# A change to a kernel

A Trainium2 kernel in raw Bass. Each change is traced through the code before it is run; then its result is given, and at the end why.

## The inputs

From the reference program:

~~~python
kernel_name = 'mk_prb_d1_jaxref_r4_622d3a'
~~~

The reference program's inputs, by name, type and shape:

~~~text
L0_attn_x: float32 [4, 2048, 512]
L0_attn_Wq: float32 [512, 512]
L0_attn_Wk: float32 [512, 128]
L0_attn_Wv: float32 [512, 128]
L0_attn_Wo: float32 [512, 512]
L0_ffn_gate_w: float32 [32, 512]
L0_ffn_w_gate_up: float32 [32, 512, 704]
L0_ffn_w_down: float32 [32, 352, 512]
L0_ffn_ws_gate_up: float32 [512, 1408]
L0_ffn_ws_down: float32 [704, 512]
~~~

## The kernel

This version passes the check below. Parts that the changes do not touch are left out, as marked.

~~~python
from contextlib import ExitStack
import concourse.bass as bass
from concourse import mybir
ALU = mybir.AluOpType
ACT = mybir.ActivationFunctionType
AX = mybir.AxisListType
F32 = mybir.dt.float32
F32R = mybir.dt.float32r
BF16 = mybir.dt.bfloat16
U32 = mybir.dt.uint32
ds = bass.ds
P = 128
B, S, D = 4, 2048, 512
T = B * S
NH, NKV, HD = 16, 4, 32
# ... lines 16 to 33 left out
BG = B * NKV
# ... lines 35 to 50 left out
def stage_a(nc, t, route):
    ctx = ExitStack()
    with ctx:
# ... lines 54 to 57 left out
        def sem(name):
            return ctx.enter_context(nc.semaphore(name))
# ... lines 60 to 65 left out
        before = sb("before", [P, P], BF16)
# ... lines 67 to 162 left out
        dve_pass, pe_pass, sp_pass, pool_pass = (sem(f"{e}_pass_a") for e in ("dve", "pe", "sp", "pool"))
# ... lines 164 to 195 left out
        def _(sp):
# ... lines 197 to 203 left out
            for n, (src, hi, lo, cols) in enumerate(pieces):
# ... lines 205 to 211 left out
            def body(c, nxt, nxt2):
                sp.wait_ge(ysb_done, c * NT + 2)
                sp.sem_inc(sp_pass, 1)
                sp.dma_start(y_sb[:], chunk(x_d, c)).then_inc(xr_in, 16)
                sp.wait_ge(qlo_done, c * (NKV + 1) + NKV + 1)
                sp.sem_inc(sp_pass, 1)
                sp.wait_ge(qhi_done, c * (NKV + 1) + NKV + 1)
                sp.sem_inc(sp_pass, 1)
# ... lines 220 to 224 left out
                sp.sem_inc(sp_pass, 1)
                sp.dma_start(chunk(v_d, c), v_t[:]).then_inc(qkv_out, 16)
                if nxt:
                    sp.wait_ge(ln_done, c * NT + 2 * NT)
                    sp.sem_inc(sp_pass, 1)
# ... lines 230 to 233 left out
                sp.sem_inc(sp_pass, 1)
                sp.dma_start(chunk(base_d, c), y_sb[:]).then_inc(y_out, 16)
                sp.wait_ge(y_out, c * 16 + 16)
                sp.sem_inc(sp_pass, 1)
            sp.wait_ge(w_lo_done, NPC)
            with sp.Fori(0, NC - 2) as c:
# ... lines 240 to 247 left out
        def _(pool):
            pool.wait_ge(tab_init, 48)
            with pool.Fori(0, NC - 1) as c:
                pool.wait_ge(slots_done, c + 1)
                pool.sem_inc(pool_pass, 1)
                store_entries(nc, pool, t, route)
                pool.wait_ge(tab_out, c * (16 * NT * TOPK) + 16 * NT * TOPK)
                pool.sem_inc(pool_pass, 1)
        @block.scalar
        def _(act):
# ... lines 258 to 302 left out
            with act.Fori(0, NC - 1) as c:
# ... lines 304 to 306 left out
        def _(dve):
# ... lines 308 to 333 left out
            def ln_variance(c):
                dve.wait_ge(x_free, c * NT + NT)
                dve.sem_inc(dve_pass, 1)
# ... lines 337 to 374 left out
            def body(c, nxt):
# ... lines 376 to 410 left out
                dve.sem_inc(dve_pass, 1)
# ... lines 412 to 414 left out
                dve.sem_inc(dve_pass, 1)
# ... lines 416 to 481 left out
            with dve.Fori(0, NC - 1) as c:
# ... lines 483 to 485 left out
        def _(pe):
# ... lines 487 to 516 left out
            def body(c, nxt):
                pe.wait_ge(xlo_done, c * KC + KC)
                for i, (col, width) in enumerate([(C_G, E), (C_V, P)] + [(C_Q + g * P, P) for g in range(NKV)] +
# ... lines 520 to 522 left out
                    if i == 1:
                        pe.wait_ge(l_done, c + 1)
                        pe.wait_ge(pos_read, 2 * c)
                        pe.sem_inc(pe_pass, 1)
# ... lines 527 to 570 left out
            with pe.Fori(0, NC - 1) as c:
# ... lines 572 to 591 left out
    def sem(name):
        return ctx.enter_context(nc.semaphore(name))
# ... lines 594 to 602 left out
def load_qk(sp, t, att, i, p, c):
# ... lines 604 to 613 left out
    for r, src in enumerate((qh, qh, ql)):
        sp.dma_start(qst[p][r * HD:(r + 1) * HD, :, cols].bitcast(F32),
                     src[:, cols].rearrange("(h d) s -> d h s", d=HD)).then_inc(qk_in[p][c], 16)
    for r, src in enumerate((kh, kl, kh)):
# ... lines 618 to 624 left out
def stage_m(nc, t, route, att):
    ctx = ExitStack()
    with ctx:
# ... lines 628 to 631 left out
        def sem(name):
            return ctx.enter_context(nc.semaphore(name))
# ... lines 634 to 664 left out
        dve_pass = sem("dve_pass_m")
# ... lines 666 to 762 left out
        def _(dve):
# ... lines 764 to 771 left out
            def reduce(n):
                h, qt, j, k0, w, wr, d = pieces[n]
                dve.wait_ge(m_done, n + 1)
                if d is None:
                    V.tensor_reduce(mx[:, h * NKT + qt, j:j + 1], mps[:, n % R, 0:wr], AX.X,
                                    ALU.max).then_inc(mred_done, 1)
                else:
                    dve.sem_inc(dve_pass, 1)
# ... lines 780 to 839 left out
            def down(n, k):
                q = n % NQ
                if k == 0:
                    pe.wait_ge(ht_read, n + 1)
                    if n:
                        pe.wait_ge(y_done, n)
                w = P if k < IC - 1 else IT
                last = M(yps[0:CAP, :], hidt[q % 2][0:w, k, :], wdn[q][0:w, k, :], start=(k == 0), stop=(k == IC - 1))
                if k == IC - 1:
                    last.then_inc(dn_done, 1)
            pe.wait_ge(init_v, 4)
            pe.wait_ge(cst_in, 32)
            for n in range(early):
                piece(n)
            rows(0)
            for e in range(E):
                todo = quota(e)
                for n in todo[:1]:
                    piece(n)
                if e:
                    turn_hidden(e - 1)
                gate(e)
                for n in todo[1:2]:
                    piece(n)
                up(e)
                for n in todo[2:3]:
                    piece(n)
                if e < E - 1:
                    rows(e + 1)
                for n in todo[3:4]:
                    piece(n)
                if e == TAIL:
                    pe.wait_ge(mred_done, NM + 1 + R)
                    TR(mps[0:MROW, NM % R, 0:P], neg[:], ident[:]).then_inc(m_done, 1)
                for k in range(IC):
                    if e:
                        down(e - 1, k)
                    for n in todo[4 + k:5 + k]:
                        piece(n)
                assert len(todo) <= 4 + IC
            turn_hidden(E - 1)
            for k in range(IC):
                down(E - 1, k)
def stage_b(nc, t, att):
    ctx = ExitStack()
    with ctx:
        def sb(name, shape, dt=F32):
            return ctx.enter_context(nc.sbuf_tensor(name, shape, dt))
        def ps(name, shape):
            return ctx.enter_context(nc.psum_tensor(name, shape, F32))
        def sem(name):
            return ctx.enter_context(nc.semaphore(name))
        def two(name, shape, dt=F32):
            return [sb(f"{name}{p}", shape, dt) for p in range(2)]
        LAG = 2
        RP = 16
        qst, kst, vst, mx, neg, negt, ident, bias = (
            att[n] for n in ("qst", "kst", "vst", "mx", "neg", "negt", "ident", "bias"))
        prb = sb("prb", [P, RP, 2, CH])
        psum2 = [two(f"psum2{g}", [P, 2, CH]) for g in range(2)]
        num = two("num", [P, CH])
        den = two("den", [P, CH])
        rden = two("rden", [P, CH])
        out = two("att", [P, CH])
        ones = sb("ones_b", [P, HD])
        sps = ps("sps", [P, R, CH])
        mps = ps("mps", [P, R, CH])
        ops = ps("ops", [P, CH])
        dps = ps("dps", [P, CH])
        init_v = sem("init_b")
        qk_in, v_in, c_in, c_done, m_done, mred_done = (
            att[n] for n in ("qk_in", "v_in", "c_in", "c_done", "m_done", "mred_done"))
        att_out = sem("att_out")
        s_done = sem("s_done")
        exp_done = sem("exp_done")
        sel_done = sem("sel_done")
        pv_done = sem("pv_done")
        add_done = sem("add_done")
        ones_done = sem("ones_done")
        num_done = sem("num_done")
# ... lines 920 to 926 stand in the diff
        steps = [(j, kt, r if r >= 0 else -1) for j, kt, r in steps]
# ... lines 928 to 934 stand in the diff
        NM = len(pieces)
        MI = NM + 1
        M1 = 37
        work = [1.0 * (CH - max(r, 0) * P) + (1.1 if steps[k - LAG][2] < 0 else 1.6) *
                (CH - max(steps[k - LAG][2], 0) * P) + CH for k, (j, kt, r) in enumerate(steps)][:M1]
        for k in range(M1):
            if any(k - LAG - 1 - part in lasts for part in range(NT)) or LAG <= k < LAG + NT:
                work[k] -= 400
        cost = [64 + piece[5] for piece in pieces]
        def upto(k):
            share = sum(work[:k]) / sum(work) * sum(cost)
            return sum(1 for n in range(NM) if sum(cost[:n + 1]) <= share + 1)
        first = [upto(k) for k in range(M1)] + [NM] * (NK - M1 + 1)
        def quota(k):
            return range(first[k], first[k + 1])
        MFIN = M1
        block = ctx.enter_context(nc.Block())
        @block.sync
        def _(sp):
            def store(i, p, j):
                b = i // 2
                g = 2 * (i % 2) + p
                a = t["att"]
# ... lines 958 to 978 stand in the diff
                for j in range(JC):
                    store(BG // 2 - 1, p, j)
        @block.gpsimd
# ... lines 982 to 990 stand in the diff
                    if k - LAG - NT - 1 in lasts:
                        normalize(bg, lasts.index(k - LAG - NT - 1))
                    if prev and k == LAG + NT:
                        normalize(bg - 1, JC - 1)
                    if steps[k][2] >= 0:
# ... lines 996 to 1002 stand in the diff
                    for gi, f in enumerate(fours):
                        G = bg * NF + gi
                        for pr in range(2):
# ... lines 1006 to 1029 stand in the diff
        def _(act):
            act.sem_inc(exp_done, R)
            act.sem_inc(num_done, 1)
            act.sem_inc(den_done, 1)
            def maxima(bg, p):
                act.wait_ge(m_done, bg * MI + MI)
                act.wait_ge(c_in, 16 * bg + 16)
                nc.scalar.activation(negt[:], mps[0:GROUP * NKT, NM % R, 0:P], ACT.Copy).then_inc(c_done, 1)
                act.wait_ge(c_done, bg + 2)
                act.dma_start(qst[p][R3:R3 + 1, :, :].bitcast(F32), negt[:].bitcast(F32)).then_inc(c_in, 16)
            def take_outputs(bg, j):
                act.wait_ge(pv_done, bg * NK + lasts[j] + 1 + 8)
                act.wait_ge(att_done, bg * JC + j + 1)
                nc.scalar.activation(num[j % 2][:], ops[:], ACT.Copy).then_inc(num_done, 1)
            def take_denominators(bg, j):
                nc.scalar.activation(den[j % 2][:], dps[:], ACT.Copy).then_inc(den_done, 1)
            def group(bg, p, nxt, prev=True):
                for k, (j, kt, r) in enumerate(steps):
                    q0 = max(r, 0) * P
                    if nxt and k == MFIN + 2:
                        maxima(bg + 1, 1 - p)
                    ended = []
                    if k - LAG - 1 in lasts:
                        ended = [(bg, lasts.index(k - LAG - 1))]
                    if prev and k == LAG:
                        ended = [(bg - 1, JC - 1)]
                    for chunk in ended:
                        take_outputs(*chunk)
                    act.wait_ge(pv_done, bg * NK + k + 1)
                    kk = k - RP // 2
                    gi = [n for n, f in enumerate(fours) if f <= kk % NK < f + 4]
                    if gi and (kk >= 0 or prev):
                        taken = (2, 2, 4, 6)[kk % NK - fours[gi[0]]]
                        act.wait_ge(add_done, ADDS * (bg * NF + gi[0] - (NF if kk < 0 else 0)) + taken)
                    for h in range(GROUP):
                        act.wait_ge(s_done, bg * NU + GROUP * k + h + 1)
                        nc.scalar.activation(prb[:, (2 * k + h // 2) % RP, h % 2, q0:CH],
                                             sps[:, (GROUP * k + h) % R, q0:CH], ACT.Exp, scale=SCALE).then_inc(exp_done, 1)
                        for chunk in ended:
                            if h == 1:
                                take_denominators(*chunk)
                if not nxt:
# ... lines 1072 to 1080 stand in the diff
            V = nc.vector
            V.memset(ones[:], 1.0).then_inc(init_v, 1)
# ... lines 1083 to 1090 stand in the diff
                else:
                    V.tensor_tensor_reduce(mps[:, n % R, 0:wr], mps[:, n % R, 0:wr], bias[:, CH - wr:CH], 1.0, LOWEST,
                                           ALU.add, ALU.max, mx[:, h * NKT + qt, j:j + 1]).then_inc(mred_done, 1)
            def negate(bg):
                dve.wait_ge(mred_done, bg * MI + NM + R)
                V.tensor_reduce(neg[:], mx[:], AX.X, ALU.max, negate=True).then_inc(mred_done, 1)
            def invert(bg, j, part):
                if part == 0:
                    dve.wait_ge(den_done, bg * JC + j + 2)
                cols = slice(part * P, (part + 1) * P)
                V.reciprocal(rden[j % 2][:, cols], den[j % 2][:, cols]).then_inc(rden_done, 1)
            def group(bg, p, nxt, prev=True):
                for k in range(NK):
                    if nxt:
                        for n in quota(k):
                            reduce(bg + 1, 1 - p, n)
                        if k == MFIN:
                            negate(bg + 1)
                    for part in range(NT):
                        if k - LAG - 1 - part in lasts:
                            invert(bg, lasts.index(k - LAG - 1 - part), part)
                        if prev and k == LAG + part:
                            invert(bg - 1, JC - 1, part)
                if not nxt:
# ... lines 1115 to 1123 stand in the diff
            M, TR = nc.tensor.matmul, nc.tensor.transpose
            def piece(bg, p, n):
                h, qt, j, k0, w, wr, d = pieces[n]
                if h == 0 and j == 0 and qt % NT == 0:
                    c = qt // NT
                    pe.wait_ge(qk_in[p][c], 96 * (bg // 2) + 96)
                if n < R and n % R == NM % R:
                    pe.wait_ge(c_done, bg + 1)
                elif n < R:
                    before = max(m for m in range(NM) if m % R == n)
                    pe.wait_ge(mred_done, bg * MI + before + 1 - MI + R)
                else:
                    pe.wait_ge(mred_done, bg * MI + n + 1)
                out = mps[:, n % R, :]
                M(out[:, 0:w], qst[p][0:R3, h, qt * P:(qt + 1) * P], kst[p][0:R3, k0:k0 + w],
# ... lines 1139 to 1145 stand in the diff
            pe.sem_inc(ones_done, 4)
            def scores(bg, p, k, h):
                j, kt, r = steps[k]
                q0 = min(max(r, 0) * P, CH - 2 * P)
                u = GROUP * k + h
                before = u - R if u >= R else max(m for m in range(NU) if m % R == u % R) - NU
                pe.wait_ge(exp_done, bg * NU + before + 1 + R)
                M(sps[:, u % R, q0:CH], kst[p][0:R3 + 1, kt * P:(kt + 1) * P],
                  qst[p][0:R3 + 1, h, j * CH + q0:(j + 1) * CH], start=True, stop=True).then_inc(s_done, 1)
            def output(bg, p, k):
                j, kt, r = steps[k]
                q0 = max(r, 0) * P
                pe.wait_ge(exp_done, bg * NU + GROUP * (k + 1) + R)
                if r >= 0:
                    pe.wait_ge(sel_done, bg * 2 * len(diag) + 2 * diag.index(k) + 2)
                if kt == 0:
                    pe.wait_ge(num_done, bg * JC + j + 1)
                if r == 0 and j <= 1:
                    pe.wait_ge(den_done, bg * JC + j + 1)
                for h in range(GROUP):
                    last = M(ops[HD * h:HD * (h + 1), q0:CH], vst[p][:, kt, :],
                             prb[:, (2 * k + h // 2) % RP, h % 2, q0:CH], start=(kt == 0), stop=(r == 3),
                             skip_group_check=True)
                if r >= 0:
                    for h in range(GROUP):
                        last = M(dps[HD * h:HD * (h + 1), q0:CH], ones[:],
                                 prb[:, (2 * k + h // 2) % RP, h % 2, q0:CH], start=(r == 0 and j <= 1),
                                 stop=(r == 3), skip_group_check=True)
                last.then_inc(pv_done, 1)
            def sum_of_four(bg, gi):
                j, kt, _ = steps[fours[gi]]
                opens = kt == 0 and j > 1
                if opens:
                    pe.wait_ge(den_done, bg * JC + j + 1)
                for pr in range(2):
                    pe.wait_ge(add_done, ADDS * (bg * NF + gi) + ADDS - 1 + pr)
                    for hh in range(2):
                        h = 2 * pr + hh
                        last = M(dps[HD * h:HD * (h + 1), :], ones[:], psum2[gi % 2][pr][:, hh, :],
                                 start=opens, stop=False, skip_group_check=True)
                    last.then_inc(ones_done, 1)
            def group(bg, p, nxt, prev=True):
                for k in range(NK):
                    todo = list(quota(k)) if nxt else []
                    for h in range(GROUP):
                        scores(bg, p, k, h)
                        for n in todo[h:h + 1]:
                            piece(bg + 1, 1 - p, n)
                    for gi, f in enumerate(fours):
                        if k == f + DUE:
                            sum_of_four(bg, gi)
                    if k >= LAG:
                        output(bg, p, k - LAG)
                    elif prev:
                        output(bg - 1, 1 - p, NK + k - LAG)
                    for n in todo[GROUP:]:
                        piece(bg + 1, 1 - p, n)
                    if nxt and k == MFIN:
                        turn(bg + 1, 1 - p)
                if not nxt:
                    for k in range(NK - LAG, NK):
                        output(bg, p, k)
            def ready(bg, p):
                pe.wait_ge(v_in[p], 16 * (bg // 2) + 16)
# ... lines 1210 to 1219 stand in the diff
    ctx = ExitStack()
    with ctx:
        def sb(name, shape, dt=F32):
            return ctx.enter_context(nc.sbuf_tensor(name, shape, dt))
        def sem(name):
            return ctx.enter_context(nc.semaphore(name))
        def two(name, shape, dt=F32):
            return [sb(f"{name}{p}", shape, dt) for p in range(2)]
        wo = sb("wo", [P, KC, D])
        wo_hi = sb("wo_hi", [P, KC, D], F32R)
        wo_lo = sb("wo_lo", [P, KC, D], F32R)
        a_in = two("a_in", [P, KC, CH])
        a_hi = two("a_hi", [P, KC, CH], F32R)
        a_lo = two("a_lo", [P, KC, CH], F32R)
        NQ = 4
        y = [sb(f"y_c{q}", [P, NT, D]) for q in range(NQ)]
        ops = ctx.enter_context(nc.psum_tensor("cps", [P, 8, D], F32))
        w_in = sem("wo_in")
        w_hi = sem("wo_hi_done")
        w_lo = sem("wo_lo_done")
        a_ld = [sem("a_ld0"), sem("a_ld1")]
        y_ld = [sem(f"y_ld{q}") for q in range(NQ)]
        hi_done = sem("a_hi_done")
        lo_done = sem("a_lo_done")
        o_done = sem("o_done")
        y_done = sem("yc_done")
        y_st = [sem(f"y_st{q}") for q in range(NQ)]
        sp_pass = sem("sp_pass_c")
        block = ctx.enter_context(nc.Block())
        def rows(ap, c):
            v = ap.rearrange("(c t p) d -> c p t d", p=P, t=NT)
            return v[c] if isinstance(c, int) else v[ds(c, 1)].rearrange("o p t d -> (o p) t d")
        def load_att(sp, c, p):
            a = t["att"]
            if isinstance(c, int):
                a = a[c // JC, :, :, (c % JC) * CH:(c % JC + 1) * CH].rearrange("g p s -> p g s")
            else:
                a = a[ds(c // JC, 1), :, :, ds((c % JC) * CH, CH)].rearrange("o g p s -> (o p) g s")
            sp.dma_start(a_in[p][:], a).then_inc(a_ld[p], 16)
        def load_base(sp, c, q):
            sp.dma_start(y[q][:], rows(t["base"][0:T, :], c)).then_inc(y_ld[q], 16)
        @block.sync
        def _(sp):
            def body(i, nxt):
                for q in range(NQ):
                    c = NQ * i + q
                    if nxt or q < NQ - 2:
                        sp.wait_ge(lo_done, c + 1)
                        sp.sem_inc(sp_pass, 1)
                        load_att(sp, c + 2, q % 2)
                    if nxt or q < NQ - 3:
                        sp.wait_ge(y_st[(q + 3) % NQ], 16 * i + 16)
                        sp.sem_inc(sp_pass, 1)
                        load_base(sp, c + 3, (q + 3) % NQ)
            sp.sem_inc(y_st[NQ - 1], 16)
            load_att(sp, 0, 0)
            sp.dma_start(wo[:], t["w_o"].rearrange("(k p) n -> p k n", p=P)).then_inc(w_in, 16)
            load_att(sp, 1, 1)
            for q in range(NQ - 1):
                load_base(sp, q, q)
            with sp.Fori(0, NC // NQ - 1) as i:
                body(i, True)
            body(NC // NQ - 1, False)
        @block.scalar
        def _(act):
            def high(i, q):
                p = q % 2
                act.wait_ge(a_ld[p], 32 * i + 16 * (q // 2) + 16)
                act.wait_ge(o_done, NT * (NQ * i + q + 1))
                nc.scalar.activation(a_hi[p][:], a_in[p][:], ACT.Copy).then_inc(hi_done, 1)
            def store(c, q):
                act.wait_ge(y_done, NT * (c + 1))
                act.dma_start(rows(t["out"], c), y[q][:]).then_inc(y_st[q], 16)
            def body(i, after=True):
                for q in range(NQ):
                    high(i, q)
                    if q or after:
                        store(NQ * i + q - 1, (q - 1) % NQ)
            act.wait_ge(w_in, 16)
            nc.scalar.activation(wo_hi[:], wo[:], ACT.Copy).then_inc(w_hi, 1)
            body(0, False)
            with act.Fori(0, NC // NQ - 1) as i:
# ... lines 1302 to 1306 left out
        def _(dve):
# ... lines 1308 to 1324 left out
            with dve.Fori(0, NC // NQ - 1) as i:
# ... lines 1326 to 1328 left out
        def _(pe):
            pe.sem_inc(o_done, 2 * NT)
            pe.wait_ge(w_lo, 1)
            with pe.Fori(0, NC // 2) as i:
# ... lines 1333 to 1390 left out
~~~

## The check

Each version is built for the chip and then run in the instruction-level simulator with its race detector on. The run must end, and the outputs must be finite and agree with the reference within bounds. A version can fail by a data race, a semaphore race, a deadlock, NaN or inf, wrong values, a read of memory that it has not written, or a refusal by the build. The simulator fills memory that was never written with NaN and refuses most reads of bytes that still belong to an earlier tile.

## Change 1, to the kernel above

~~~diff
--- before.py
+++ after.py
@@ -920,7 +920,6 @@
         den_done = sem("den_done")
         rden_done = sem("rden_done")
         att_done = sem("att_done")
-        pe_pass, sp_pass, pool_pass, dve_pass = (sem(f"{e}_pass_b") for e in ("pe", "sp", "pool", "dve"))
         steps = [(j, kt, kt - JC * j) for j in range(JC) for kt in range(JC * (j + 1))]
         NK = len(steps)
         NU = GROUP * NK
@@ -928,7 +927,7 @@
         fours = [n for n, (j, kt, r) in enumerate(steps) if r < 0 and kt % 4 == 0]
         NF = len(fours)
         ADDS = 6
-        DUE = 7
+        DUE = 9
         diag = [n for n, (j, kt, r) in enumerate(steps) if r >= 0]
         lasts = [n for n, (j, kt, r) in enumerate(steps) if r == 3]
         pieces = maxima_pieces()
@@ -958,21 +957,17 @@
                 a = a[b, g] if isinstance(i, int) else a[ds(b, 1), ds(g, 1)].rearrange("o u p s -> (o u p) s")
                 bg = 2 * i + p
                 sp.wait_ge(att_done, bg * JC + j + 3)
-                sp.sem_inc(sp_pass, 1)
                 sp.dma_start(a[:, j * CH:(j + 1) * CH], out[j % 2][:]).then_inc(att_out, 16)
                 sp.wait_ge(att_out, 16 * (bg * JC + j + 2))
-                sp.sem_inc(sp_pass, 1)
             sp.sem_inc(att_out, 16)
-            with sp.Fori(0, BG // 2 - 1) as i:
+            for i in range(BG // 2 - 1):
                 for p in range(2):
                     for j in range(JC - 1):
                         store(i, p, j)
                     for c in range(JC):
                         sp.wait_ge(s_done, (2 * i + p) * NU + GROUP * (lasts[-2] + 1 + NT * (c + 1)))
-                        sp.sem_inc(sp_pass, 1)
                         load_qk(sp, t, att, i + 1, p, c)
                     sp.wait_ge(pv_done, (2 * i + p) * NK + NK + 8)
-                    sp.sem_inc(sp_pass, 1)
                     load_v(sp, t, att, i + 1, p)
                     store(i, p, JC - 1)
             for p in range(2):
@@ -982,9 +977,7 @@
         def _(pool):
             def normalize(bg, j):
                 pool.wait_ge(rden_done, NT * (bg * JC + j + 1))
-                pool.sem_inc(pool_pass, 1)
                 pool.wait_ge(att_out, 16 * (bg * JC + j))
-                pool.sem_inc(pool_pass, 1)
                 nc.gpsimd.tensor_tensor(out[j % 2][:], num[j % 2][:], rden[j % 2][:], ALU.mult).then_inc(att_done, 1)
             def group(bg, prev):
                 for k in range(NK):
@@ -996,7 +989,6 @@
                         q0 = steps[k][2] * P
                         for pr in range(2):
                             pool.wait_ge(exp_done, bg * NU + GROUP * k + 2 * pr + 2 + R)
-                            pool.sem_inc(pool_pass, 1)
                             blk = prb[:, (2 * k + pr) % RP, :, q0:q0 + P]
                             nc.gpsimd.affine_select(out=blk, in_=blk, compare_op=ALU.is_ge, fill=0.0, base=0,
                                                     pattern=[[0, 2], [1, P]], channel_multiplier=-1).then_inc(sel_done, 1)
@@ -1006,24 +998,18 @@
                             acc4 = psum2[gi % 2][pr][:]
                             if k == f + 2:
                                 pool.wait_ge(exp_done, bg * NU + GROUP * (f + 1) + 2 * pr + 2 + R)
-                                pool.sem_inc(pool_pass, 1)
                                 pool.wait_ge(ones_done, 2 * G + pr + 1)
-                                pool.sem_inc(pool_pass, 1)
                                 nc.gpsimd.tensor_tensor(acc4, prb[:, (2 * f + pr) % RP],
                                                         prb[:, (2 * (f + 1) + pr) % RP], ALU.add).then_inc(add_done, 1)
                             elif k in (f + 3, f + 4):
                                 pool.wait_ge(exp_done, bg * NU + GROUP * (k - 1) + 2 * pr + 2 + R)
-                                pool.sem_inc(pool_pass, 1)
                                 pool.wait_ge(add_done, ADDS * G + 2 * (k - f - 3) + pr + 1)
-                                pool.sem_inc(pool_pass, 1)
                                 nc.gpsimd.tensor_tensor(acc4, acc4, prb[:, (2 * (k - 1) + pr) % RP],
                                                         ALU.add).then_inc(add_done, 1)
             pool.sem_inc(att_done, 2)
             group(0, False)
-            with pool.Fori(0, BG // 2 - 1) as i:
-                group(2 * i + 1, True)
-                group(2 * i + 2, True)
-            group(BG - 1, True)
+            for bg in range(1, BG):
+                group(bg, True)
             normalize(BG - 1, JC - 1)
             pool.wait_ge(att["y_out"], 16 * E)
         @block.scalar
@@ -1072,9 +1058,8 @@
                     take_outputs(bg, JC - 1)
                     take_denominators(bg, JC - 1)
             group(0, 0, True, prev=False)
-            with act.Fori(0, BG // 2 - 1) as i:
-                group(2 * i + 1, 1, True)
-                group(2 * i + 2, 0, True)
+            for bg in range(1, BG - 1):
+                group(bg, bg % 2, True)
             group(BG - 1, 1, False)
         @block.vector
         def _(dve):
@@ -1083,8 +1068,6 @@
             def reduce(bg, p, n):
                 h, qt, j, k0, w, wr, d = pieces[n]
                 dve.wait_ge(m_done, bg * MI + n + 1)
-                if d is not None:
-                    dve.sem_inc(dve_pass, 1)
                 if d is None:
                     V.tensor_reduce(mx[:, h * NKT + qt, j:j + 1], mps[:, n % R, 0:wr], AX.X,
                                     ALU.max).then_inc(mred_done, 1)
@@ -1115,9 +1098,8 @@
                     for part in range(NT):
                         invert(bg, JC - 1, part)
             group(0, 0, True, prev=False)
-            with dve.Fori(0, BG // 2 - 1) as i:
-                group(2 * i + 1, 1, True)
-                group(2 * i + 2, 0, True)
+            for bg in range(1, BG - 1):
+                group(bg, bg % 2, True)
             group(BG - 1, 1, False)
         @block.tensor
         def _(pe):
@@ -1139,7 +1121,6 @@
                   start=True, stop=True).then_inc(m_done, 1)
             def turn(bg, p):
                 pe.wait_ge(mred_done, bg * MI + MI + R)
-                pe.sem_inc(pe_pass, 1)
                 TR(mps[0:GROUP * NKT, NM % R, 0:P], neg[:], ident[:]).then_inc(m_done, 1)
             pe.wait_ge(init_v, 1)
             pe.sem_inc(pv_done, 8)
@@ -1210,10 +1191,9 @@
                 pe.wait_ge(c_in, 16 * bg + 32)
             ready(0, 0)
             group(0, 0, True, prev=False)
-            with pe.Fori(0, BG // 2 - 1) as i:
-                for bg, p in ((2 * i + 1, 1), (2 * i + 2, 0)):
-                    ready(bg, p)
-                    group(bg, p, True)
+            for bg in range(1, BG - 1):
+                ready(bg, bg % 2)
+                group(bg, bg % 2, True)
             ready(BG - 1, 1)
             group(BG - 1, 1, False)
 def stage_c(nc, t):
~~~

### Trace

1. Hunks in order.
 - Semaphores `pe_pass, sp_pass, pool_pass, dve_pass` are deleted.
 - `DUE` goes 7 to 9. It sets the PE step of `sum_of_four` (reads `psum2`, writes bank `dps`, increments `ones_done`).
 - SP: three `sem_inc(sp_pass, 1)` sites besides the load ones go, and `Fori` becomes a Python `range`. It touches `out`, `qst`, `kst`, `vst`.
 - Pool: the `pool_pass` increments go in `normalize`, the diagonal select and the four-adds. The loop becomes `for bg in range(1, BG)`.
 - ACT, DVE, PE: the pair loops become `for bg in range(1, BG - 1)` with `p = bg % 2`. `dve_pass` and `pe_pass` increments go.

2. Do the deleted increments carry a wait? In the printed stage_b lines no `wait_ge` names a `_pass` semaphore. Every removed line is an increment standing behind a wait, and all those waits remain: `pool.wait_ge(ones_done, 2 * G + pr + 1)`, `sp.wait_ge(att_out, ...)`, `pe.wait_ge(mred_done, bg * MI + MI + R)`. Nothing printed loses a data order.

3. Does the unrolling visit the same groups? BG = 4*4 = 16. Old: group 0, then i = 0..6 giving 1..14 with p = 1,0, then 15. New: 0, then 1..14 with p = bg % 2, then 15 with p = 1. These are identical. Pool: 0, then 1..15, the same. SP: i = 0..6, then the tail with i = 7. In `store`, an integer i takes `a[b, g]`, the branch that the tail already uses. The body of `load_qk` is partly left out, so its use of i cannot be checked here.

4. Step table. CH = 512 follows from S = 2048 with four chunks (JC = 4, NT = 4).
 - `steps` holds j=0 at 0..3, j=1 at 4..11, j=2 at 12..23, j=3 at 24..39, so NK = 40. M1 = 37 fits inside it.
 - `lasts` = 3, 11, 23, 39.
 - `fours` needs r < 0 and kt % 4 == 0: 4 (j=1), 12 and 16 (j=2), 24, 28, 32 (j=3). NF = 6.

5. When does PE now sum each four? `if k == f + DUE: sum_of_four(bg, gi)` stands inside `for k in range(NK)`. With 9 the steps are 13, 21, 25, 33, 37 and 41. With 7 they were 11, 19, 23, 31, 35 and 39. The loop ends at k = 39, so k = 41 never occurs. Does another place catch gi = 5? The `if not nxt:` tail calls only `output(bg, p, k)`, and the `elif prev` branch calls only `output(bg - 1, ...)`. Hence gi = 5 is summed in no group. For j = 3 the denominators in `dps` lack kt 8..11, which would be wrong values if the run got that far.

6. Do the five remaining sums stay in order with `dps`? gi=0 at k = 13 stands before `output(11)`, which runs later in the same k, and after `output(8)` at k = 10 opened `dps` with start=True. gi=1 at k = 21 opens j=2 before `output(20)` at k = 22, and waits `den_done` for j=1. gi=2 at k = 25 precedes `output(23)`. gi=3 at 33 opens j=3 before `output(36)` at 38, and gi=4 at 37 follows it. The Trainium skill says matmuls start and complete in program order, so these placements hold.

7. What does the missing sum do to `ones_done`? `pe.sem_inc(ones_done, 4)` starts it at 4, and each sum adds 2 (one `last.then_inc(ones_done, 1)` per pr). Pool, at k = f + 2 for G = 6*bg + gi, waits for 2G + 1 and 2G + 2. To reach 2G + 2, G - 1 sums must be done. In the passing version every sum of index up to G - 2 gives exactly that. Now each group supplies 5 sums instead of 6.

8. Group 0, by hand.
 - G=0 waits 1, 2 and G=1 waits 3, 4: the initial 4 meets them.
 - G=2 at pool k = 18 waits 6: sum 0 (PE k = 13) gives 6.
 - G=3 at pool k = 26 waits 8: sum 1 (k = 21).
 - G=4 at pool k = 30 waits 10: sum 2 (k = 25).
 - G=5 at pool k = 34 waits 12: sum 3 (k = 33).
 The group ends with five sums, and `ones_done` = 14.

9. Group 1, the slack gone by one.
 - G=6 waits 13, 14: met by 14. The last reader of `psum2[0]` was sum gi=4 of group 0, which that 14 includes, so no overwrite race.
 - G=7 at pool k = 14 waits 16: sum gi=0 of group 1, PE k = 13.
 - G=8 at pool k = 18 waits 18: sum gi=1, PE k = 21.
 Can PE reach k = 21 while Pool stands at 18? Exp at k = 20 has kk = 12 and needs only adds of gi=1, finished at pool k = 16. The diagonal of j=2 begins at step 20, whose output comes at PE k = 22. Yes.
 - G=9 at k = 26 waits 20: gi=2 at PE k = 25.
 - G=10 at k = 30 waits 22: gi=3 at PE k = 33. Exp at k = 32, 33 needs adds of gi=3 only, and those are done.
 - G=11 at k = 34 waits 24: gi=4 at PE k = 37. Exp at 36, 37 has kk = 28, 29 and needs only gi=4 adds. The select for step 36 is needed by `output(36)` at PE k = 38, later than the sum.
 So group 1 gets through. Ten sums in all: `ones_done` = 4 + 20 = 24.

10. Group 2, pool k = 6, gi=0, G = 12, pr = 0: the wait is `ones_done` >= 25, and the value stands at 24. Who can raise it? Only the next sum, gi=0 of group 2 at PE k = 13. That one first executes `pe.wait_ge(add_done, ADDS * (bg * NF + gi) + ADDS - 1 + pr)` = 6*12 + 5 = 77. `add_done` comes only from Pool's two-operand adds, 6 per G, so it is 72 after G = 11, and Pool cannot issue the 73rd before passing 25. PE needs 77, Pool needs 25: a closed cycle.

11. Could any other increment break it? `ones_done` is incremented printed only by the initial 4 and by `sum_of_four`. ACT reaches the same wall: at k = 12, kk = 4, it waits `add_done` >= 72 + 2. PE then stalls on `exp_done`. None of these frees Pool.

12. Weighing. The missing gi=5 sum already corrupts `dps` for j=3 in groups 0 and 1, but those finite values are compared only after the run ends. The cycle at group 2 depends on counts alone, so it holds on every schedule, and 16 groups mean it is reached. No race on `psum2` or `dps` was found before it in the printed lines. The forecast is a hang in stage_b, with Pool waiting for 25 on `ones_done` and PE for 77 on `add_done`.

Verdict before the run: it deadlocks (chance of passing: 2 in 100).

### Result

The version deadlocked.

~~~text
DeadlockException: Deadlock detected!
simulate(): machine quiescent with 22 timeline(s) still parked — deadlock:
  core 0 I-15196: parked on SemWait { wait: SyncWait { sync_type: semaphore, id: 166, ant_name: Some("m_done"), wait_mode: sem_ge_imm, wait_value: Some(529), wait_reg: None }, receive_overhead_ns: 7 }
  core 0 I-21750: parked on SemWait { wait: SyncWait { sync_type: semaphore, id: 196, ant_name: Some("sel_done"), wait_mode: sem_ge_imm, wait_value: Some(74), wait_reg: None }, receive_overhead_ns: 12 }
  core 0 I-4462: parked on SemWait { wait: SyncWait { sync_type: semaphore, id: 203, ant_name: Some("att_done"), wait_mode: sem_ge_imm, wait_value: Some(11), wait_reg: None }, receive_overhead_ns: 0 }
[cut]
~~~

## Trying a fix

Steps 5 and 10 found it. Of the cut message, `sel_done` 74 = 2*32 + 2*4 + 2 is PE at `output(8)`, group 2: it parks at k = 10, before step 10's 77. `att_done` 11 is SP's `store` for group 2, j = 0. Both need Pool, stuck at k = 6.

~~~diff
--- before.py
+++ after.py
@@ -1174,5 +1174,5 @@
                             piece(bg + 1, 1 - p, n)
                     for gi, f in enumerate(fours):
-                        if k == f + DUE:
+                        if k == min(f + DUE, NK - 1):
                             sum_of_four(bg, gi)
                     if k >= LAG:
~~~

The sixth sum now falls at k = 39, where the passing version had it, before `output(37)`; the other five keep `DUE = 9`. Each group again adds 12 to `ones_done`, so Pool's 25 in group 2 is met by the end of group 1. Pool at k = 34 needs the sum at PE k = 33, which needs none of gi = 5's adds. The remaining risk is a fault from group 2 onward, in the unrolled loops or left-out lines. Chance of passing: 88 in 100.

The patched version passed the check.

The run confirms that a sixth sum at k = 39 lets every group end with outputs within bounds; it was not run on a chip. The patch cures the fault and adds no wait. It gives up part of the change: the last four of each group is summed 7 steps after its start, not 9, while the other five keep 9. By the step numbers, setting `DUE` back to 7 would also put all six sums inside the loop, but it takes back that line of the change; it was not run.

## Why change 1 failed

The rule comes from the code: a wait must be reachable by the increments that are still issued. The test on `DUE` was as open in the passing kernel; the value 7 protected it, since 32 + 7 = 39 is the last step. The counts hold on every schedule, so a chip would hang too; the Trainium skill's page on debugging hangs lists unsatisfiable waits as a usual cause.

The trace in hindsight. Steps 5, 7 and 10 decided it, by the lost sum and the count of `ones_done`.

Step 12's "PE for 77 on `add_done`" is false: PE stops earlier, at k = 10, on `sel_done`. Step 10's 77 is what the next sum would need, at a wait that PE does not reach. Step 11 is false in "at k = 12, kk = 4, it waits `add_done` >= 72 + 2" and "PE then stalls on `exp_done`": ACT gets no scores for k = 11, so it stops on `s_done`. Step 1 counts "three" SP increments besides the load ones; there are two.

Step 4's JC = 4 and NT = 4 rested on left-out lines; the message's counts agree with JC = 4. The second fault, denominators missing kt 8..11, was not run to a comparison; the patched version lacks it, since its sum precedes `output(39)`.

To carry over. When a constant that delays work inside a loop over steps is raised, check that the last start plus the delay still falls inside the loop, or that the next group and the tail carry it. Then count the semaphore that the lost work would have raised against its waits, group by group.
